# A change to a kernel

A Trainium2 kernel in raw Bass. Each change is traced through the code before it is run; then its result is given, and at the end why.

## The inputs

From the reference program:

~~~python
kernel_name = 'mk_perceiver_d2_seqx_r4_f1c90a'
~~~

The reference program's inputs, by name, type and shape:

~~~text
x: float32 [8, 64, 512]
ctx_1024: float32 [8, 1601, 256]
mask_BxS2_bf1: bool [8, 1601]
L0_xattn_Wq: float32 [512, 512]
L0_xattn_bq: float32 [512]
L0_xattn_Wk: float32 [256, 512]
L0_xattn_bk: float32 [512]
L0_xattn_Wv: float32 [256, 512]
L0_xattn_bv: float32 [512]
L0_xattn_Wkv_dca: float32 [256, 1024]
L0_xattn_bkv_dca: float32 [1024]
L0_xattn_qn_w: float32 [32]
L0_xattn_qn_b: float32 [32]
L0_xattn_kn_w: float32 [32]
L0_xattn_kn_b: float32 [32]
L0_xattn_kn_dca_w: float32 [32]
L0_xattn_kn_dca_b: float32 [32]
L0_xattn_Wo: float32 [512, 512]
L0_xattn_bo: float32 [512]
L0_attn_W_Q: float32 [16, 128, 512]
L0_attn_W_K: float32 [16, 128, 512]
L0_attn_W_V: float32 [16, 128, 512]
L0_attn_W_O: float32 [16, 512, 128]
L0_ffn_gate_w: float32 [8, 512]
L0_ffn_w_up: float32 [1408, 512]
L0_ffn_w_gate: float32 [1408, 512]
L0_ffn_w_down: float32 [512, 1408]
L0_ffn_up_A: float32 [8, 16, 512]
L0_ffn_up_B: float32 [8, 1408, 16]
L0_ffn_gate_A: float32 [8, 16, 512]
L0_ffn_gate_B: float32 [8, 1408, 16]
L0_ffn_down_A: float32 [8, 16, 1408]
L0_ffn_down_B: float32 [8, 512, 16]
L1_xattn_Wq: float32 [512, 2048]
L1_xattn_Wk: float32 [256, 1024]
L1_xattn_Wv: float32 [256, 1024]
L1_xattn_Wo: float32 [2048, 512]
L1_attn_w_qkv: float32 [2560, 512]
L1_attn_w_o: float32 [512, 2048]
L1_ffn_w_up: float32 [1024, 512]
L1_ffn_w_down: float32 [512, 1024]
~~~

## The kernel

This version passes the check below. Parts that the changes do not touch are left out, as marked.

~~~python
from contextlib import ExitStack
import numpy as np
import concourse.bass as bass
import concourse.mybir as mybir
F32 = mybir.dt.float32
F32R = mybir.dt.float32r
BF16 = mybir.dt.bfloat16
U8 = mybir.dt.uint8
U32 = mybir.dt.uint32
ALU = mybir.AluOpType
ACT = mybir.ActivationFunctionType
AX = mybir.AxisListType
P = 128
B, S, D = 8, 64, 512
# ... lines 15 to 17 left out
CC = DKV // P
# ... lines 19 to 24 left out
class Stage:
    held = []
    def __init__(self, nc, name):
        self.nc, self.name, self.stack = nc, name, ExitStack()
# ... lines 29 to 32 left out
    def sb(self, name, shape, dt=F32):
        return self.stack.enter_context(self.nc.sbuf_tensor(f"{self.name}_{name}", shape, dt))
    def psum(self):
        return self.stack.enter_context(self.nc.psum_tensor(f"{self.name}_ps", [P, 8, BANK], F32))
    def sem(self, name):
        Stage.held.append(self.nc.alloc_semaphore(f"{self.name}_{name}"))
        return Stage.held[-1]
class Bank:
    def __init__(self, st, ps, index, uses):
        self.at, self.uses = ps[:, index, :], uses
        self.full, self.free = st.sem(f"full{index}"), st.sem(f"free{index}")
# ... lines 44 to 46 left out
    def wait_full(self, eng, step, use):
        eng.wait_ge(self.full, self.uses * step + use + 1)
        return self.at
    def wait_copied(self, eng, step, use):
        eng.wait_ge(self.free, self.uses * step + use + 2)
class Schedule:
    def __init__(self, steps):
        self.steps, self.part, self.place, self.counts = steps, None, {}, {}
    def begin(self, part):
        self.part = part
    def add(self, name, bank):
# ... lines 58 to 74 left out
class Link:
    def __init__(self, st, name):
        self.sem, self.n = st.sem(name), 0
    def __call__(self, eng, ins):
        ins.then_inc(self.sem, 1)
        self.n += 1
        eng.wait_ge(self.sem, self.n)
# ... lines 82 to 85 left out
class NormTranspose:
    def __init__(self, st, c, ps, banks=(0, 1), transposed=True, apart=False):
        self.c, self.ps, self.banks, self.transposed, self.apart = c, ps, banks, transposed, apart
        self.stats = st.sb("ln_stats", [P, T, 6])
        self.meanvar = st.sb("ln_meanvar", [P, T, 2])
        self.rstd = st.sb("ln_rstd", [P, T])
        self.stats_done = st.sem("ln_stats_done")
        self.meanvar_done = st.sem("ln_meanvar_done")
        self.rstd_done = st.sem("ln_rstd_done")
        self.xn_done = st.sem("ln_xn_done")
        self.flipped = st.sem("ln_flipped")
        self.xT_done = st.sem("ln_xT_done")
# ... lines 98 to 143 left out
class NormSplit(NormTranspose):
    def __init__(self, st, c, ps, banks, xT, apart=False):
        super().__init__(st, c, ps, banks, apart=apart)
        self.xT, self.x_hi, self.x_done = xT, st.sem("ln_x_hi"), st.sem("ln_x_done")
    def turned(self, t):
        src = self.ps[:, self.banks[t], :]
# ... lines 150 to 190 left out
def load_x(nc, c, x):
    with Stage(nc, "load") as st:
        loaded = st.sem("loaded")
# ... lines 194 to 212 left out
class SmallSoftmax:
    def __init__(self, st, scale, mask, groups=T, keys=P):
        self.scale, self.mask, self.groups, self.keys = scale, mask, groups, keys
        self.logits = [st.sb(f"logits{i}", [P, groups, keys]) for i in range(2)]
        self.probs = [st.sb(f"probs{i}", [P, groups, keys]) for i in range(2)]
        self.rowmax = st.sb("rowmax", [P, 2, groups])
        self.rowsum = st.sb("rowsum", [P, 2, groups])
        self.scores_ready = st.sem("scores_ready")
        self.masked = st.sem("masked")
        self.max_done = st.sem("max_done")
        self.shifted = st.sem("shifted")
        self.exp_done = st.sem("exp_done")
        self.sum_done = st.sem("sum_done")
        self.inverse_done = st.sem("inverse_done")
        self.probs_ready = st.sem("probs_ready")
        self.probs_flipped = st.sem("probs_flipped")
# ... lines 229 to 279 left out
        ps = st.psum()
# ... lines 281 to 298 left out
def x0_queries_and_side_keys(nc, c, d, ps, qT, wkv, bk, kn, ctxT, load_context):
    with Stage(nc, "x0a") as st:
        ln = NormTranspose(st, c, ps)
        exact = st.sb("exact", [P, CC, 2, 2, 8 * HD0])
        wq = st.sb("wq", [P, DC, D])
# ... lines 304 to 328 left out
        vec = Link(st, "vec")
# ... lines 330 to 349 left out
        with nc.Block() as block:
            @block.sync
            def _(sp):
                def load(sem, dst, src):
                    sp.dma_start(dst, src).then_inc(sem, 16)
# ... lines 355 to 398 left out
            def _(v):
# ... lines 400 to 431 left out
                weights = [(s, k) for s in range(2) for k in range(CC + 1)]
# ... lines 433 to 585 left out
def x0_main_attention(nc, c, d, ps, qT, wkv, bk, kn, ctxT, y, load_context, y_loaded, load_output, wo, bo, wo_loaded):
    with Stage(nc, "x0b") as st:
# ... lines 588 to 610 left out
        ones = st.sb("ones", [P, 32])
# ... lines 612 to 667 left out
        shifted, exp_done, summed, pv_done = st.sem("shifted"), st.sem("exp_done"), st.sem("summed"), st.sem("pv_done")
# ... lines 669 to 681 left out
        def steps(before, step):
            for e in BEFORE:
                before(e)
            for seq in range(B):
                part = "first" if seq == 0 else "last" if seq == B - 1 else "body"
                for n in range(LAST if part == "last" else TILES):
                    step(part, seq, n)
# ... lines 689 to 1137 left out
HA, HDA = 16, 128
def self_attention_0(nc, c, d):
    with Stage(nc, "a0") as st:
        ps = st.psum()
        wn = [[st.sb(f"wn{u}{k}", [P, D]) for k in range(3)] for u in range(2)]
# ... lines 1143 to 1167 left out
        def window(h, text):
            return [(h + {"W": 1, "N": -1, "F": -1, "V": -1, "O": -2}.get(w[0], 0), w[0], int(w[1:] or 0))
                    for w in text.split()]
        EVEN = "W0 P0 N W1 W2 P1 O F S V G"
        ODD = "W0 P0 N W1 P1 P2 P3 W2 O F S V G"
        STEPS = HA // 2 - 2
# ... lines 1174 to 1181 left out
        for part in ("prologue", "body", "last"):
# ... lines 1183 to 1194 left out
        def wait_full(eng, part, i, name):
            bank, n = sched.find(part, i, name)
            eng.wait_ge(full[bank], n + 1)
            return ps[:, bank, :], free[bank]
        def wait_copied(eng, part, i, name):
            bank, n = sched.find(part, i, name)
            eng.wait_ge(free[bank], n + 2)
        def steps(eng, body):
            body("prologue", 0, 0)
            with eng.Fori(0, STEPS) as i:
                body("body", i, 2 * i + 2)
            body("last", STEPS, HA - 2)
# ... lines 1207 to 1391 left out
HT = HF // P
ALPHA = 2.0
class FirstWeights:
    def __init__(self, st, d):
        self.d = d
        self.wn = [[st.sb(f"wn{u}{k}", [P, D]) for k in range(2)] for u in range(2)]
        self.bn = [[st.sb(f"bn{u}{k}", [P, P]) for k in range(2)] for u in range(2)]
        self.adn = [st.sb(f"adn{u}", [P, P]) for u in range(2)]
        self.wdn = [st.sb(f"wdn{u}", [P, DC, P]) for u in range(2)]
        self.xT = [st.sb(f"xT{i}", [P, DC, B * S], F32R) for i in ("hi", "lo")]
        self.loaded = [st.sem(f"loaded{u}") for u in range(2)]
        self.loaded_d = [st.sem(f"loaded_d{u}") for u in range(2)]
        self.x_hi, self.x_done = st.sem("x_hi"), st.sem("x_done")
    def load(self, sp, u, m):
        d, rows = self.d, bass.ds(m * P, P)
        for k, w in enumerate((d["L0_ffn_w_up"], d["L0_ffn_w_gate"])):
            sp.dma_start(self.wn[u][k][:, :], w[rows, :]).then_inc(self.loaded[u], 16)
        sp.dma_start(self.adn[u][:, :], d["L0_ffn_down_A"][:, :, rows].rearrange("e r h -> (e r) h")
                     ).then_inc(self.loaded[u], 16)
        for k, w in enumerate((d["L0_ffn_up_B"], d["L0_ffn_gate_B"])):
            sp.dma_start(self.bn[u][k][:, :].rearrange("p (e r) -> p e r", e=E),
                         w[:, rows, :].rearrange("e p r -> p e r")).then_inc(self.loaded[u], 16)
# ... lines 1414 to 1418 left out
        ps = st.psum()
# ... lines 1420 to 1427 left out
def ffn_routing(nc, c, d, ps, cb, mk, a0, ad, bdT, first):
    with Stage(nc, "fr") as st:
# ... lines 1430 to 1445 left out
        loaded, loaded_b = st.sem("loaded"), st.sem("loaded_b")
        vec = Link(st, "vec")
# ... lines 1448 to 1454 left out
        with nc.Block() as block:
            @block.sync
            def _(sp):
                for dst, src in ((gw[:, :], d["L0_ffn_gate_w"]), (pick[:, :, :], c.tables["pick"]), (expert[:, :], c.tables["expert"]),
                                 (an[0][:, :], d["L0_ffn_up_A"].rearrange("e r d -> (e r) d")),
                                 (an[1][:, :], d["L0_ffn_gate_A"].rearrange("e r d -> (e r) d"))):
                    sp.dma_start(dst, src).then_inc(loaded, 16)
# ... lines 1462 to 1472 left out
            def _(pe):
                pe.wait_ge(loaded, 80)
# ... lines 1475 to 1533 left out
            def _(v):
# ... lines 1535 to 1553 left out
                v.tensor_tensor(gates, gates, spread(gmax[:, :], S), ALU.subtract).then_inc(exp_in, 1)
# ... lines 1555 to 1557 left out
                v.tensor_tensor(gates, gates, spread(gsum[:, :], S), ALU.mult).then_inc(gates_ready, 1)
                v.wait_ge(loaded, 80)
# ... lines 1560 to 1573 left out
def ffn_hidden(nc, c, d, ps, cb, mk, a0, ad, bdT, first_weights):
    with Stage(nc, "fh") as st:
        split_pair = lambda name, shape: [st.sb(f"{name}{i}", shape, F32R) for i in ("hi", "lo")]
        wn, bn, adn, wdn = first_weights.wn, first_weights.bn, first_weights.adn, first_weights.wdn
        xT, x_hi, x_done = first_weights.xT, first_weights.x_hi, first_weights.x_done
        loaded, loaded_d = first_weights.loaded, first_weights.loaded_d
# ... lines 1580 to 1588 left out
        low = [st.sb(f"low{s}", [P, B * S]) for s in range(2)]
# ... lines 1590 to 1603 left out
        U, G, LOW = ps[:, 2, :], ps[:, 3, :], (ps[:, 4, :], ps[:, 5, :])
        def window(off, text):
            return [(off + {"W": 1, "w": 1, "L": 1, "l": 1, "A": -1}.get(w[0], 0), w[0], int(w[1:] or 0))
                    for w in text.split()]
        TILE = "U0 G0 W0 W1 w0 w1 U1 G1 A0 A1 L l D d"
        STEPS = (HT - 3) // 2
# ... lines 1610 to 1617 left out
        for part in ("prologue", "body", "last"):
# ... lines 1619 to 1628 left out
        def wait_full(eng, part, i, name):
            bank, n = sched.find(part, i, name)
            eng.wait_ge(full[bank], n + 1)
            return ps[:, bank, :], free[bank]
        def wait_copied(eng, part, i, name):
            bank, n = sched.find(part, i, name)
            eng.wait_ge(free[bank], n + 2)
        def steps(eng, body):
            body("prologue", 0, -1)
            with eng.Fori(0, STEPS) as i:
                body("body", i, 2 * i + 1)
            body("last", STEPS, HT - 2)
        def nth_of_parity(part, i, off):
            return (i if part != "prologue" else -1) + (off + 1) // 2
        with nc.Block() as block:
# ... lines 1644 to 1657 left out
            def _(pe):
# ... lines 1659 to 1661 left out
                def body(part, i, first):
                    for off, op, k in plan(part):
                        u, h = (off + 1) % 2, first + off
                        nth = nth_of_parity(part, i, off)
                        if op in "WLD":
                            out, done = wait_free(pe, part, i, (off, op, k))
                            if op == "W" and k == 0:
                                pe.wait_ge(loaded[u], 80 * nth + 80)
# ... lines 1670 to 1701 left out
                for t in range(T):
                    bank = ps[:, (2, 3, 6, 7)[t], :]
                    cols = slice(t * P, (t + 1) * P)
# ... lines 1705 to 1709 left out
                    pe.matmul(bank, low[0][:, cols], bdT[:, :], start=False, stop=True).then_inc(projected, 1)
# ... lines 1711 to 1718 left out
                def body(part, i, first):
                    for off, op, k in plan(part):
                        u, h = (off + 1) % 2, first + off
                        if op in "wld":
                            src, done = wait_full(act, part, i, (off, op.upper(), k))
                        if op == "w":
                            act.activation(wT[u][k][0][:, :], src, ACT.Copy).then_inc(w_hi, 1)
                        if op == "l":
                            act.activation(adT[u][:, :], src[:, 2 * P:3 * P], ACT.Copy).then_inc(w_hi, 1)
                            act.activation(bT[u][0][:, :], src[:, 0:2 * P], ACT.Copy).then_inc(w_hi, 1)
                            if part == "prologue" and h == 0:
                                high_inputs()
                        if op == "d":
                            act.activation(wdT[0][:, bass.ds(h, 1), :].rearrange("p a n -> p (a n)"), src, ACT.Copy
                                           ).then_inc(wd_hi, 1)
                        if op == "U":
                            act.wait_ge(u_ready, 2 * h + k + 1)
                            act.wait_ge(prod_done, 2 * h + k + 1)
                            act.activation(silu[k], U, ACT.Silu).then_inc(silu_done, 1)
                steps(act, body)
            @block.gpsimd
            def _(g_):
                def body(part, i, first):
                    for off, op, k in plan(part):
                        u, h = (off + 1) % 2, first + off
                        if op == "G" and k == 1:
                            hi, lo = (a[:, bass.ds(h, 1), :].rearrange("p a n -> p (a n)") for a in mixed)
                            g_.wait_ge(both_done, h + 1)
                            g_.sem_inc(apart, 1)
                            g_.tensor_copy(hi, both[u][:, :]).then_inc(mixed_hi, 1)
                            g_.wait_ge(mixed_hi, h + 1)
                            g_.sem_inc(apart, 1)
                            split(g_, hi, lo, both[u][:, :]).then_inc(mixed_done, 1)
                steps(g_, body)
            @block.vector
            def _(v):
# ... lines 1755 to 1762 left out
                def body(part, i, first):
                    for off, op, k in plan(part):
# ... lines 1765 to 1781 left out
                        if op == "G":
                            v.wait_ge(silu_done, 2 * h + k + 3)
                            v.wait_ge(g_ready, 2 * h + k + 1)
                            v.tensor_tensor(prod[k], silu[k], G, ALU.mult).then_inc(prod_done, 1)
                            v.wait_ge(prod_done, 2 * h + k + 3)
                            v.tensor_tensor(ch[u][k], prod[k], cb[k][:, :], ALU.mult).then_inc(ch_done, 1)
# ... lines 1788 to 1800 left out
                v.tensor_tensor(low[0][:, :], low[0][:, :], low[1][:, :], ALU.add).then_inc(low_done, 1)
# ... lines 1802 to 1809 left out
OUT_PAIR = 2
# ... lines 1811 to 1813 left out
        ps = st.psum()
# ... lines 1815 to 1829 left out
def x1_queries(nc, c, d, ps, qz, wkT, mask8, load_context, mask_loaded):
    PARTS = H1 // 2
    with Stage(nc, "x1a") as st:
        wq = st.sb("wq", [P, DC, H1 * HD1])
# ... lines 1834 to 1840 left out
        part = lambda i: slice(i * H1 * HD1 // PARTS, (i + 1) * H1 * HD1 // PARTS)
        flips = [Bank(st, ps, 2 + i, 0) for i in range(2)]
        q_banks = [Bank(st, ps, 4 + i, 0) for i in range(2)]
        with nc.Block() as block:
# ... lines 1845 to 1860 left out
            def _(g):
                ln.gpsimd(g)
                g.wait_ge(w_hi, 1)
                split(g, w2[0][:, :, part(0)], w2[1][:, :, part(0)], wq[:, :, part(0)]).then_inc(first_done, 1)
# ... lines 1865 to 1889 left out
            def _(act):
                for bank in (*flips, *q_banks):
                    act.sem_inc(bank.free, 1)
                def high(i):
                    act.wait_ge(wq_loaded[i], 16)
                    act.activation(w2[0][:, :, part(i)], wq[:, :, part(i)], ACT.Copy).then_inc(w_hi, 1)
# ... lines 1896 to 1908 left out
            def _(v):
                ln.vector(v)
                ln.vector_low(v)
                for i in range(1, PARTS):
                    v.wait_ge(w_hi, i + 1)
                    split(v, w2[0][:, :, part(i)], w2[1][:, :, part(i)], wq[:, :, part(i)]).then_inc(w_done, 1)
def x1_attention(nc, c, d, ps, qz, wkT, y, mask8, load_context, y_loaded, mask_loaded):
    with Stage(nc, "x1b") as st:
# ... lines 1917 to 1925 left out
        py = st.sb("py", [P, CC, COLS])
# ... lines 1927 to 1966 left out
        shifted, exp_done, summed = st.sem("shifted"), st.sem("exp_done"), st.sem("summed")
# ... lines 1968 to 1978 left out
        def steps(eng, step):
            for n in range(TILES):
                step("first", 0, 0, n)
            with eng.Fori(0, (B - 2) // 2) as i:
                for par in range(2):
                    for n in range(TILES):
                        step("body", 2 * i + (1 + par), 1 - par, n)
            for n in range(TILES + 22):
                step("last", B - 1, (B - 1) % 2, n)
        with nc.Block() as block:
# ... lines 1989 to 2006 left out
            def _(pe):
# ... lines 2008 to 2031 left out
                def make_output(i, tiles=range(T)):
# ... lines 2033 to 2039 left out
                    last = i == H1 // OUT_PAIR - 1
# ... lines 2041 to 2049 left out
                def step(part, seq, par, n):
# ... lines 2051 to 2060 left out
                    if f is not None:
                        pe.wait_ge(summed, (KT - 1) * (2 * seq + f + 1))
                        pe.wait_ge(rowmax_done, 2 * B if part == "last" and f == 1 else 2 * seq + f + 2)
# ... lines 2064 to 2130 left out
            def _(g_):
                def step(part, seq, par, n):
                    t = lagged(part, n, LAG_SUB)
                    if t is not None and t % KT:
# ... lines 2135 to 2137 left out
                        if kt == 1:
                            g_.wait_ge(sum_flipped, 2 * seq + t // KT + 1)
                            old = ring[0:m, key_slot(par, t - 1, LIFE), :]
                        else:
                            g_.wait_ge(summed, (KT - 1) * (2 * seq + t // KT) + (kt - 1))
                        g_.wait_ge(exp_done, TILES * seq + (t + 1))
                        g_.sem_inc(apart, 1)
                        g_.tensor_tensor(total[half][0:m, :], old, src, ALU.add).then_inc(summed, 1)
                    kt = n - SPLIT_FROM
                    if 0 <= kt < KT:
                        m = size(kt)
                        hi, lo = (a[0:m, kt, :] for a in yv)
                        g_.wait_ge(yv_hi, KT * seq + (kt + 1))
                        split(g_, hi, lo, y[0:m, kt, :]).then_inc(yv_done, 1)
                    if part == "last" and n == FIRST_AT:
                        g_.wait_ge(w_hi, 1)
                        split(g_, *w2[0], wo[0]).then_inc(w_first, 1)
                steps(g_, step)
            @block.vector
            def _(v):
                v.wait_ge(mask_loaded, 2 * B * 16)
                v.tensor_scalar(mask_rows[0:KT * B, :], mask8[:, :], 1.0, BIG, ALU.subtract, ALU.mult).then_inc(mask_ready, 1)
# ... lines 2160 to 2167 left out
                def step(part, seq, par, n):
# ... lines 2169 to 2179 left out
                    if t is not None:
# ... lines 2181 to 2185 left out
                        v.tensor_tensor(slot, slot, ps[0:m, M_BANK, :], ALU.subtract).then_inc(shifted, 1)
                    f = half_at(part, n, 28)
                    if f is not None:
                        inv = inverse[:, f % 2, :]
                        v.wait_ge(sum_flipped, 2 * seq + f + 3)
                        v.tensor_reduce(inv, four(ps[:, X_BANK, :]), AX.X, ALU.add).then_inc(rowsum_done, 1)
# ... lines 2192 to 2199 left out
                    if n < TILES and n % KT:
# ... lines 2201 to 2211 left out
                        v.scalar_tensor_tensor(run[half][0:m, :], ps[0:m, S_BANK + n % 2, :], keymask[0:m, kt:kt + 1],
                                               old, ALU.add, ALU.max).then_inc(max_done, 1)
                    f = half_at(part, n, 13)
                    if f is not None:
                        v.wait_ge(max_flipped, 2 * seq + f + 1)
                        v.tensor_reduce(rowmax[:, f % 2, :], four(ps[:, X_BANK, :]), AX.X, ALU.max).then_inc(rowmax_done, 1)
                    f = half_at(part, n, 30)
                    if f is not None:
                        v.wait_ge(sum_spread, 2 * seq + f + 1)
                        v.wait_ge(out_full, 2 * seq + f + 1)
                        for ch in range(CC):
                            v.wait_ge(out_kept, 2 * (2 * seq + f) + (ch + 1))
                            v.tensor_tensor(py[:, ch, :], out_sb[:, ch, :], ps[:, X_BANK, :], ALU.mult).then_inc(normed, 1)
# ... lines 2225 to 2238 left out
            def _(act):
# ... lines 2240 to 2255 left out
                def step(part, seq, par, n):
# ... lines 2257 to 2281 left out
                    if n < TILES:
# ... lines 2283 to 2287 left out
                        if old is not None:
                            act.wait_ge(p_done, TILES * seq + (old + 1))
                            act.wait_ge(summed, (KT - 1) * (2 * seq + old // KT) + max(old % KT, 1))
# ... lines 2291 to 2315 left out
                    if part == "last" and n == W_AT:
                        high_weights(0)
                    if part == "last" and n == Z_AT:
                        act.wait_ge(out_done, 2 * B + 1)
                        high_rows(0)
                    if part == "last" and n == NEXT_AT:
                        high_rows(1)
                        high_weights(1)
                steps(act, step)
                act.wait_ge(out_done, 2 * B + 2)
                for i in range(2, H1 // OUT_PAIR):
                    act.wait_ge(used, i - 1)
                    high_rows(i)
# ... lines 2329 to 2335 stand in the diff
        wn = [st.sb(f"wn{u}", [P, D]) for u in range(2)]
        won = [st.sb(f"won{u}", [P, DC, P]) for u in range(2)]
# ... lines 2338 to 2372 left out
        def window(off, text):
            return [(off + {"W": 1, "Q": 1, "A": 1, "F": -1, "V": -1, "O": -2}.get(w[0], 0), w[0], int(w[1:] or 0))
                    for w in text.split()]
        HEAD = "W R0 F0 F1 O G S Q N V C"
        INNER = "W R0 F0 F1 O G S Q N V"
        TAIL = "W R0 A0 F0 F1 O G A1 S"
        PAIRS = KVR * PAIRSR
        STEPS = KVR - 1
        def plan(part):
            if part == "prologue":
                return (window(1, "A0 L A1 W X") + window(2, "B") + window(1, "Q") + window(2, "R1 W R0 G S C Q N")
                        + window(3, "W R0 F0 F1 G S Q N V"))
# ... lines 2385 to 2391 stand in the diff
            sched.begin(part)
            fill = 0
            for entry in plan(part):
                for name in fills(*entry):
                    sched.add(name, fill % 4)
                    fill += 1
                if part == "body" and entry in ((2, "B", 0), (1, "Q", 0), (3, "Q", 0)):
# ... lines 2399 to 2403 left out
        def wait_full(eng, part, i, name):
            bank, n = sched.find(part, i, name)
            eng.wait_ge(full[bank], n + 1)
            return ps[:, bank, :], free[bank]
        def wait_copied(eng, part, i, name):
            bank, n = sched.find(part, i, name)
            eng.wait_ge(free[bank], n + 2)
        def head_no(part, i, off):
# ... lines 2412 to 2421 stand in the diff
            def _(sp):
                w = d["L1_attn_w_qkv"]
                def load_query(u, m):
                    sp.dma_start(wn[u][:, :], w[bass.ds(m * P, P), :]).then_inc(wn_loaded[u], 16)
# ... lines 2426 to 2443 left out
                for b in range(2):
                    sp.dma_start(causal[S * b:S * b + S, :], c.tables["causal"][S * b:S * b + S, S * b:S * b + S]
# ... lines 2446 to 2449 left out
                with sp.Fori(0, KVR - 1) as g:
                    sp.wait_ge(kv_done, 2 * g + 2)
                    sp.sem_inc(apart, 1)
                    load_kv(g + 1)
                    for j in range(PAIRSR):
# ... lines 2455 to 2461 stand in the diff
                g_.wait_ge(tables_loaded, 80)
                def body(part, i, first):
                    for off, op, k in plan(part):
                        if op != "R":
                            continue
                        n = rotation_no(part, i, off, k)
                        src = plain[2 if k else off % 2]
                        g_.wait_ge(plain_done, n + 1)
                        first_query = k == 0 and (off + 2) % PAIRSR == 0
# ... lines 2471 to 2478 stand in the diff
                pe.sem_inc(sm.masked, 2)
                def body(part, i, first):
                    for off, op, k in plan(part):
                        u, m, g = off % 2, first + off, head_no(part, i, off)
                        nth = (PAIRSR // 2 * i if part != "prologue" else -2) + (1 + off // 2)
# ... lines 2484 to 2489 left out
                        if op == "W":
                            pe.wait_ge(wn_loaded[u], 16 * nth + 16)
                            pe.sem_inc(apart, 1)
# ... lines 2493 to 2498 stand in the diff
                            for j in range(DC):
# ... lines 2500 to 2555 left out
                        if op == "V":
                            used = [sched.find(part, i, name)[0] for name in fills(off, op, k)]
                            for half in range(2):
                                if sched.find(part, i, (off, "F", half))[0] not in used:
                                    wait_copied(pe, part, i, (off, "F", half))
# ... lines 2561 to 2571 left out
                        if op == "O":
                            pe.wait_ge(z_done, m + 1)
                            pe.wait_ge(wo_done, m + 1)
                            final = part == "last" and off == 1
# ... lines 2576 to 2584 left out
                                      skip_group_check=True)
                steps(pe, body)
# ... lines 2587 to 2599 stand in the diff
                                sm.scalar_exp(act, half, 2 * m + half)
                            continue
                        if op == "V":
# ... lines 2603 to 2610 left out
                        if op == "G":
# ... lines 2612 to 2626 left out
                            act.sem_inc(v_done, 1)
                        if op == "F":
# ... lines 2629 to 2644 stand in the diff
                        if op == "V":
                            for r in range(2):
# ... lines 2647 to 2653 left out
                        if op in "WG":
                            src, done = wait_full(v, part, i, (off, op, k))
                            hi_done, lo_done, (hi, lo) = {"W": (wT_hi, wT_done, wT[u]), "G": (wo_hi, wo_done, woT[u])}[op]
# ... lines 2657 to 2669 left out
                        if op == "R":
# ... lines 2671 to 2673 left out
                            v.tensor_tensor(crossed[:, :], src, sine[:, :], ALU.mult).then_inc(done, 1)
# ... lines 2675 to 2682 left out
                        if op == "N":
                            for half in range(2):
                                sm.vector_after_exp(v, half, 2 * m + half)
                steps(v, body)
                for t in range(T):
                    v.wait_ge(projected, t + 1)
                    v.tensor_tensor(c.X[:, t, :], c.X[:, t, :], ps[:, 4 + t, :], ALU.add)
HI = 1024
# ... lines 2691 to 2736 stand in the diff
        xqT = [st.sb(f"xqT{i}", [P, 8, P], BF16) for i in range(2)]
        h = [st.sb(f"h{i}", [P, HI]) for i in range(2)]
        hT = [st.sb(f"hT{i}", [P, 8, P], F32R) for i in ("hi", "lo")]
# ... lines 2740 to 2746 stand in the diff
        rescale = st.sem("rescale")
        xq_ready, xq_flipped, xqT_done = st.sem("xq_ready"), st.sem("xq_flipped"), st.sem("xqT_done")
        product_ready, up_read, down_read = st.sem("product_ready"), st.sem("up_read"), st.sem("down_read")
        h_ready, h_flipped, h_hi, h_done = st.sem("h_ready"), st.sem("h_flipped"), st.sem("h_hi"), st.sem("h_done")
        W, Y = ps[:, 2:4, :], ps[:, 6:8, :]
# ... lines 2752 to 2756 left out
        with nc.Block() as block:
            @block.gpsimd
            def _(g):
                ln.gpsimd(g)
                for t in range(T):
                    rows = slice(t * P, (t + 1) * P)
                    g.wait_ge(x_hi, t + 1)
                    split(g, xT[0][:, :, rows], xT[1][:, :, rows], c.xT[:, :, rows]).then_inc(x_done, 1)
# ... lines 2765 to 2773 stand in the diff
                        for j in range(4):
                            col = m * D + j * P if k == 0 else j * HI + m * P
                            mm = pe.transpose(out[:, j * P:(j + 1) * P], wq[k][:, col:col + P], identb[:, :])
                        mm.then_inc(w_full, 1)
# ... lines 2778 to 2803 left out
                def multiply(n):
# ... lines 2805 to 2817 left out
                    for o in range(1 if down else 2):
                        for j in range(chunks):
                            rhs = wT[1][:, j, :] if down else wT[0][:, j, o * BANK:(o + 1) * BANK]
                            mm = pe.matmul(Y[:, o, :], xqT[n % 2][:, j, :], rhs, start=(j == 0), stop=(j == chunks - 1))
                        if not down:
# ... lines 2823 to 2836 stand in the diff
                    transform(n)
                    if n == 4:
                        flip_weights(1)
# ... lines 2840 to 2843 left out
            def _(act):
                def copy_weights(k):
                    for m in range(8):
                        n = 8 * k + m
                        act.wait_ge(w_full, n + 1)
                        src = ps[:, 4 + n % 2, :].bitcast(BF16)[:, 0:4 * P].rearrange("p (j n) -> p j n", n=P)
                        dst = wT[0][:, :, m * P:(m + 1) * P] if k == 0 else wT[1][:, m, :].rearrange("p (j n) -> p j n", n=P)
                        act.activation(dst, src, ACT.Copy).then_inc(w_free, 1)
# ... lines 2852 to 2865 left out
                def hidden(n):
# ... lines 2867 to 2870 left out
                    for o in range(2):
                        part = h[t % 2][:, o * BANK:(o + 1) * BANK]
                        act.wait_ge(product_ready, 2 * n + o + 1)
                        if t >= 2:
                            act.wait_ge(h_flipped, 2 * (t - 2) + o + 1)
# ... lines 2876 to 2888 stand in the diff
                    high(n)
                    if n == 4:
                        copy_weights(1)
                    flipped(n - 1)
                    hidden(n - 1)
# ... lines 2894 to 2904 stand in the diff
                    if down:
                        for o in range(2):
# ... lines 2907 to 2915 left out
                    vec(v, v.tensor_reduce(s[:, 0:1], raw, AX.X, ALU.max, apply_absolute_value=True))
# ... lines 2917 to 2919 left out
                    v.tensor_scalar(x, raw, s[:, 1:2], ROUND, ALU.mult, ALU.add).then_inc(walsh_read, 1)
# ... lines 2921 to 2926 left out
                    back = v.tensor_scalar(s[:, 2:3], s[:, 0:1], wscale[:, down:down + 1], 1.0 / LEVELS, ALU.mult, ALU.mult)
                    if down:
                        vec(v, back)
                    else:
                        back.then_inc(rescale, 1)
                def finish(n):
                    t, down = items[n]
                    if down:
# ... lines 2935 to 2952 stand in the diff
LAYERS = [cross_attention_0, self_attention_0, expert_ffn, cross_attention_1, self_attention_1_and_ffn]
def constants():
# ... lines 2955 to 2969 left out
    hadamard = np.ones((1, 1), np.float32)
    while hadamard.shape[0] < P:
        hadamard = np.block([[hadamard, hadamard], [hadamard, -hadamard]])
    return {"cosine": rotary(np.cos), "sine": rotary(np.sin), "turn": turn, "hadamard": hadamard, "causal": causal, "pick": pick, "expert": expert, "identity": np.eye(P, dtype=np.float32), "side_mask": side}
class Chip:
    def __init__(self, sb, tables):
        self.X = sb("X", [P, T, D])
        self.xn = sb("xn", [P, T, D])
        self.xT = sb("xT", [P, DC, B * S])
        self.ident = sb("ident", [P, P])
        self.minus_half = sb("minus_half", [P, 16])
        self.tables = tables
# ... lines 2982 to 3011 left out
~~~

## The check

Each version is built for the chip and then run in the instruction-level simulator with its race detector on. The run must end, and the outputs must be finite and agree with the reference within bounds. A version can fail by a data race, a semaphore race, a deadlock, NaN or inf, wrong values, a read of memory that it has not written, or a refusal by the build. The simulator fills memory that was never written with NaN and refuses most reads of bytes that still belong to an earlier tile. The race detector takes semaphore waits and drains, with what follows from them, as order. Queue order serves between TensorE's matmuls and transposes, except in the row-tile case below; on another engine it does not order a compute instruction's write after an earlier compute instruction's read, whatever the distance. It also counts as data races, when nothing orders them, two engines on one PSUM bank and 32-partition quadrant, reads included; two matmuls from different row tiles of one tiling mode into one bank and quadrant; and two Pool instructions in which different Q7 cores both read or both write the same 16 partitions, the cores being counted from each operand's start partition. A wait on an engine's compute instruction covers its earlier compute instructions. Most reads of SBUF or PSUM bytes last written under another tensor's name are refused, padding included.

## Change 1, to the kernel above

~~~diff
--- before.py
+++ after.py
@@ -2329,7 +2329,7 @@
                     high_weights(i)
 HR, KVR, HDR = 32, 4, 64
 PAIRSR = HR // KVR // 2
-def self_attention_1(nc, c, d, load_after, gpsimd_after, scalar_after):
+def self_attention_1(nc, c, d, ternary):
     with Stage(nc, "a1") as st:
         ps = st.psum()
         split_pair = lambda name, shape: [st.sb(f"{name}{i}", shape, F32R) for i in ("hi", "lo")]
@@ -2385,7 +2385,7 @@
             if part == "body":
                 return (window(0, INNER) + window(1, TAIL) + window(2, "B") + window(1, "Q N") + window(2, "R1")
                         + window(1, "V") + window(2, HEAD) + window(3, INNER))
-            return window(0, INNER) + window(1, "R0 F0 F1 O G S N V") + window(2, "F0 F1 O V") + window(3, "O")
+            return [(0, "Z", 0)] + window(0, INNER) + window(1, "R0 F0 F1 O G S N V") + window(2, "F0 F1 O V") + window(3, "O")
         fills = lambda off, op, k: [] if op in "LXNO" else [(off, op, 0), (off, op, 1)] if op in "SV" else [(off, op, k)]
         sched = Schedule(STEPS)
         for part in ("prologue", "body", "last"):
@@ -2412,10 +2412,13 @@
             return (i if part != "prologue" else -1) + (off + 2) // PAIRSR
         def rotation_no(part, i, off, k):
             return (1 + PAIRSR) * head_no(part, i, off) + (0 if k else 1 + (off + 2) % PAIRSR)
-        def steps(eng, body):
+        def steps(eng, body, between=None):
             body("prologue", 0, -2)
-            with eng.Fori(0, STEPS) as i:
+            if between is not None:
+                between(eng)
+            with eng.Fori(0, STEPS - 1) as i:
                 body("body", i, PAIRSR * i + 2)
+            body("body", STEPS - 1, PAIRSR * (STEPS - 1) + 2)
             body("last", STEPS, PAIRS - 2)
         with nc.Block() as block:
             @block.sync
@@ -2455,7 +2458,6 @@
                         reload(j % 2, PAIRSR * g + (j + 2))
                 for j in range(2):
                     reload(j, PAIRS - 2 + j)
-                load_after(sp)
             @block.gpsimd
             def _(g_):
                 ln.gpsimd(g_)
@@ -2471,8 +2473,8 @@
                         g_.wait_ge(rotated, n if first_query else n + 1)
                         g_.sem_inc(apart, 1)
                         g_.tensor_tensor(straight[k][:, :], src[:, :], cosine[:, :], ALU.mult).then_inc(straight_done, 1)
-                steps(g_, body)
-                gpsimd_after(g_)
+                steps(g_, body, ternary.load)
+                ternary.make_signs(g_)
             @block.tensor
             def _(pe):
                 pe.sem_inc(sm.probs_flipped, 2)
@@ -2493,6 +2495,8 @@
                             for j in range(DC):
                                 mm = pe.transpose(out[:, j * P:(j + 1) * P], wn[u][:, j * P:(j + 1) * P], c.ident[:, :])
                             mm.then_inc(done, 1)
+                        if op == "Z":
+                            ternary.spread_sums(pe, out).then_inc(done, 1)
                         if op == "G":
                             pe.wait_ge(won_loaded[u], 16 * nth + 16)
                             pe.sem_inc(apart, 1)
@@ -2587,13 +2591,17 @@
             @block.scalar
             def _(act):
                 def body(part, i, first):
+                    summed = 0
                     for off, op, k in plan(part):
                         u, m, g = off % 2, first + off, head_no(part, i, off)
+                        if part == "body" and isinstance(i, int) and op in "ON" and summed < 2 * ternary.CHUNKS:
+                            ternary.sum_chunk(act, summed)
+                            summed += 1
                         if op == "L":
                             ln.scalar(act)
                         if op == "X":
                             ln.scalar_exact(act)
-                        if op in "LXNOR":
+                        if op in "LXNORZ":
                             continue
                         if op == "S":
                             for half in range(2):
@@ -2629,16 +2637,26 @@
                             act.sem_inc(sm.probs_flipped, 1)
                             act.activation(pT[k][:, :], src[:, 0:T * S], ACT.Copy).then_inc(done, 1)
                 steps(act, body)
-                scalar_after(act)
             @block.vector
             def _(v):
                 for sem in (*free, rotated):
                     v.sem_inc(sem, 1)
                 v.memset(zeros[:, :].bitcast(F32), 0.0).then_inc(zeroed, 1)
                 ln.vector(v)
+                v.memset(ternary.ones[:, :], 1.0).then_inc(ternary.ones_done, 1)
                 def body(part, i, first):
+                    quantised = 0
                     for off, op, k in plan(part):
                         u, m, g = off % 2, first + off, head_no(part, i, off)
+                        if op == "Z":
+                            src, done = wait_full(v, part, i, (off, op, k))
+                            v.tensor_reduce(ternary.wscale[:, :], src[:, 0:2 * ternary.CHUNKS].rearrange("p (k m) -> p k m", k=2),
+                                            AX.X, ALU.add).then_inc(done, 1)
+                            wait_copied(v, part, i, (off, op, k))
+                            ternary.halves(v)
+                        if part == "last" and (off, op, k) in ((-1, "F", 0), (-2, "O", 0), (1, "Q", 0), (0, "F", 0)):
+                            ternary.quantise_chunk(v, quantised)
+                            quantised += 1
                         if op == "L":
                             ln.vector_low(v)
                             v.wait_ge(tables_loaded, 80)
@@ -2691,46 +2709,75 @@
 LEVELS = 127.0
 ROUND = 1.5 * 2.0 ** 23
 FLOOR = 1e-5
+class TernaryWeights:
+    CHUNKS = 4
+    def __init__(self, st, c, d):
+        self.c, self.d = c, d
+        self.wn = [st.sb(f"wn{k}", [P, 4096]) for k in range(2)]
+        self.wq = [st.sb(f"wq{k}", [P, 4096], BF16) for k in range(2)]
+        self.hada = st.sb("hada", [P, P])
+        self.signed = [st.sb(f"signed{i}", [P, 4, P], F32R) for i in range(8)]
+        self.ones = st.sb("ones", [P, P])
+        self.wsum = st.sb("wsum", [P, 2, self.CHUNKS])
+        self.wscale = st.sb("wscale", [P, 2])
+        self.half = st.sb("half", [P, 2, 2])
+        self.low = st.sb("low", [P, 4096], BF16)
+        self.vec = Link(st, "tvec")
+        self.loaded, self.hada_loaded = [st.sem(f"loaded{k}") for k in range(2)], st.sem("hada_loaded")
+        self.signs_done, self.sums_done, self.ones_done = st.sem("signs_done"), st.sem("sums_done"), st.sem("ones_done")
+        self.compared, self.quantised = st.sem("compared"), st.sem("quantised")
+    def load(self, g):
+        d = self.d
+        g.dma_start(self.hada[:, :], self.c.tables["hadamard"]).then_inc(self.hada_loaded, 16)
+        g.dma_start(self.wn[0][:, :].rearrange("p (t n) -> p t n", n=D), d["L1_ffn_w_up"].rearrange("(t p) n -> p t n", p=P)
+                    ).then_inc(self.loaded[0], 16)
+        g.dma_start(self.wn[1][:, :].rearrange("p (t n) -> p t n", n=HI), d["L1_ffn_w_down"].rearrange("(t p) n -> p t n", p=P)
+                    ).then_inc(self.loaded[1], 16)
+    def make_signs(self, g):
+        g.wait_ge(self.hada_loaded, 16)
+        for j in range(4):
+            for m in range(4):
+                sign = -1.0 if bin(m & j).count("1") % 2 else 1.0
+                for neg in range(2):
+                    g.tensor_scalar(self.signed[j + 4 * neg][:, m, :], self.hada[:, :], -sign if neg else sign, None, ALU.mult
+                                    ).then_inc(self.signs_done, 1)
+    def sum_chunk(self, act, n):
+        k, m = divmod(n, self.CHUNKS)
+        cols = slice(1024 * m, 1024 * m + 1024)
+        act.wait_ge(self.loaded[k], 16)
+        if k:
+            act.wait_ge(self.sums_done, n - self.CHUNKS + 1)
+        act.activation(self.low[:, cols], self.wn[k][:, cols], ACT.Abs, accum_out=self.wsum[:, k, m:m + 1]
+                       ).then_inc(self.sums_done, 1)
+    def spread_sums(self, pe, out):
+        pe.wait_ge(self.ones_done, 1)
+        pe.wait_ge(self.sums_done, 2 * self.CHUNKS)
+        return pe.matmul(out[:, 0:2 * self.CHUNKS], self.ones[:, :], self.wsum[:, :, :].rearrange("p k m -> p (k m)"),
+                         start=True, stop=True)
+    def halves(self, v):
+        vec = self.vec
+        vec(v, v.tensor_scalar(self.wscale[:, :], self.wscale[:, :], 1.0 / (HI * D), FLOOR, ALU.mult, ALU.max))
+        v.tensor_scalar(self.half[:, 0, :], self.wscale[:, :], 0.5, None, ALU.mult)
+        vec(v, v.tensor_scalar(self.half[:, 1, :], self.wscale[:, :], -0.5, None, ALU.mult))
+    def quantise_chunk(self, v, m, n=1024):
+        cols = slice(n * m, n * m + n)
+        v.tensor_scalar(self.low[:, cols], self.wn[0][:, cols], self.half[:, 1, 0:1], None, ALU.is_lt
+                        ).then_inc(self.compared, 1)
+        v.wait_ge(self.compared, m + 1)
+        v.scalar_tensor_tensor(self.wq[0][:, cols], self.wn[0][:, cols], self.half[:, 0, 0:1], self.low[:, cols],
+                               ALU.is_gt, ALU.subtract).then_inc(self.quantised, 1)
 def self_attention_1_and_ffn(nc, c, d):
     with Stage(nc, "fw") as st:
-        wn = [st.sb(f"wn{k}", [P, 4096]) for k in range(2)]
-        hada = st.sb("hada", [P, P])
-        signed = [st.sb(f"signed{i}", [P, 4, P], F32R) for i in range(8)]
-        wsum = st.sb("wsum", [P, 2])
-        scrap = st.sb("scrap", [P, 4096], BF16)
-        loaded, hada_loaded = [st.sem(f"loaded{k}") for k in range(2)], st.sem("hada_loaded")
-        signs_done, sums_done = st.sem("signs_done"), st.sem("sums_done")
-        def load(sp):
-            sp.dma_start(hada[:, :], c.tables["hadamard"]).then_inc(hada_loaded, 16)
-            sp.dma_start(wn[0][:, :].rearrange("p (t n) -> p t n", n=D), d["L1_ffn_w_up"].rearrange("(t p) n -> p t n", p=P)
-                         ).then_inc(loaded[0], 16)
-            sp.dma_start(wn[1][:, :].rearrange("p (t n) -> p t n", n=HI), d["L1_ffn_w_down"].rearrange("(t p) n -> p t n", p=P)
-                         ).then_inc(loaded[1], 16)
-        def make_signs(g):
-            g.wait_ge(hada_loaded, 16)
-            for j in range(4):
-                for m in range(4):
-                    sign = -1.0 if bin(m & j).count("1") % 2 else 1.0
-                    for neg in range(2):
-                        g.tensor_scalar(signed[j + 4 * neg][:, m, :], hada[:, :], -sign if neg else sign, None, ALU.mult
-                                        ).then_inc(signs_done, 1)
-        def sum_weights(act):
-            for k in range(2):
-                act.wait_ge(loaded[k], 16)
-                if k:
-                    act.wait_ge(sums_done, k)
-                act.activation(scrap[:, :], wn[k][:, :], ACT.Abs, accum_out=wsum[:, k:k + 1]).then_inc(sums_done, 1)
-        self_attention_1(nc, c, d, load, make_signs, sum_weights)
-        ternary_ffn(nc, c, d, wn, signed, wsum, loaded, signs_done, sums_done, scrap)
-def ternary_ffn(nc, c, d, wn, signed, wsum, loaded, signs_done, sums_done, low):
+        weights = TernaryWeights(st, c, d)
+        self_attention_1(nc, c, d, weights)
+        ternary_ffn(nc, c, d, weights)
+def ternary_ffn(nc, c, d, weights):
     with Stage(nc, "tf") as st:
         ps = st.psum()
-        wq = [st.sb(f"wq{k}", [P, 4096], BF16) for k in range(2)]
+        wn, wq, low, signed, signs_done = weights.wn, weights.wq, weights.low, weights.signed, weights.signs_done
+        wscale, half = weights.wscale, weights.half
         wT = [st.sb("wupT", [P, 4, HI], BF16), st.sb("wdownT", [P, 8, D], BF16)]
         identb = st.sb("identb", [P, P], BF16)
-        ones = st.sb("ones", [P, P])
-        wscale = st.sb("wscale", [P, 2])
-        half = st.sb("half", [P, 2, 2])
         xT = [st.sb(f"xT{i}", [P, DC, B * S], F32R) for i in ("hi", "lo")]
         xh = st.sb("xh", [P, HI])
         xq = [st.sb(f"xq{i}", [P, HI], BF16) for i in range(2)]
@@ -2740,7 +2787,7 @@
         stat = st.sb("stat", [P, T, 2, 4])
         ln = NormTranspose(st, c, ps)
         vec = Link(st, "vec")
-        constants_ready, sums_spread = st.sem("constants_ready"), st.sem("sums_spread")
+        constants_ready = st.sem("constants_ready")
         quantised, w_full, w_free = st.sem("quantised"), st.sem("w_full"), st.sem("w_free")
         x_hi, x_done = st.sem("x_hi"), st.sem("x_done")
         walsh_full, walsh_read = st.sem("walsh_full"), st.sem("walsh_read")
@@ -2765,9 +2812,12 @@
             @block.tensor
             def _(pe):
                 def flip_weights(k):
-                    pe.wait_ge(quantised, k + 1)
+                    if k:
+                        pe.wait_ge(quantised, 1)
                     for m in range(8):
                         n = 8 * k + m
+                        if not k:
+                            pe.wait_ge(weights.quantised, m // 2 + 1)
                         if n >= 2:
                             pe.wait_ge(w_free, n - 1)
                         out = ps[:, 4 + n % 2, :].bitcast(BF16)
@@ -2823,14 +2873,12 @@
                             mm.then_inc(product_ready, 1)
                     if down:
                         mm.then_inc(product_ready, 2)
-                pe.wait_ge(constants_ready, 2)
-                pe.wait_ge(sums_done, 2)
-                pe.matmul(ps[:, 6, 0:2], ones[:, :], wsum[:, :], start=True, stop=True).then_inc(sums_spread, 1)
+                pe.wait_ge(constants_ready, 1)
+                flip_weights(0)
                 ln.tensor(pe)
                 pe.wait_ge(signs_done, 32)
                 transform(0)
                 transform(1)
-                flip_weights(0)
                 pe.wait_ge(w_free, 8)
                 multiply(0)
                 for n in range(2, len(items)):
@@ -2876,13 +2924,13 @@
                         act.activation(part, Y[:, o, :], ACT.Relu, scale=stat[:, t, 0, 2:3]).then_inc(up_read, 1)
                         act.wait_ge(up_read, 2 * t + o + 1)
                         act.activation(part, part, ACT.Square).then_inc(h_ready, 1)
+                copy_weights(0)
                 for t in range(T):
                     act.wait_ge(ln.flipped, t + 1)
                     act.activation(c.xT[:, :, t * P:(t + 1) * P],
                                    ps[:, ln.banks[t % 2], :].rearrange("p (k n) -> p k n", k=DC), ACT.Copy).then_inc(ln.xT_done, 1)
                     act.wait_ge(ln.xT_done, t + 1)
                     act.activation(xT[0][:, :, t * P:(t + 1) * P], c.xT[:, :, t * P:(t + 1) * P], ACT.Copy).then_inc(x_hi, 1)
-                copy_weights(0)
                 flipped(0)
                 hidden(0)
                 for n in range(2, len(items)):
@@ -2894,11 +2942,11 @@
                 flipped(len(items) - 1)
             @block.vector
             def _(v):
-                def quantise_weights(k):
-                    vec(v, v.tensor_scalar(low[:, :], wn[k][:, :], half[:, 1, k:k + 1], None, ALU.is_lt))
-                    v.scalar_tensor_tensor(wq[k][:, :], wn[k][:, :], half[:, 0, k:k + 1], low[:, :],
+                def quantise_down():
+                    vec(v, v.tensor_scalar(low[:, :], wn[1][:, :], half[:, 1, 1:2], None, ALU.is_lt))
+                    v.scalar_tensor_tensor(wq[1][:, :], wn[1][:, :], half[:, 0, 1:2], low[:, :],
                                            ALU.is_gt, ALU.subtract).then_inc(quantised, 1)
-                    v.wait_ge(quantised, k + 1)
+                    v.wait_ge(quantised, 1)
                 def transform(n):
                     t, down = items[n]
                     norm = float(1.0 / np.sqrt(np.float32(width(down))))
@@ -2935,18 +2983,12 @@
                         v.wait_ge(product_ready, 2 * n + 2)
                         v.scalar_tensor_tensor(c.X[:, t, :], ps[:, 6, :], stat[:, t, 1, 2:3], c.X[:, t, :], ALU.mult, ALU.add
                                                ).then_inc(down_read, 1)
-                v.memset(ones[:, :], 1.0).then_inc(constants_ready, 1)
                 v.tensor_copy(identb[:, :], c.ident[:, :]).then_inc(constants_ready, 1)
                 ln.vector(v)
-                v.wait_ge(sums_spread, 1)
-                vec(v, v.tensor_scalar(wscale[:, :], ps[:, 6, 0:2], 1.0 / (HI * D), FLOOR, ALU.mult, ALU.max))
-                v.tensor_scalar(half[:, 0, :], wscale[:, :], 0.5, None, ALU.mult)
-                vec(v, v.tensor_scalar(half[:, 1, :], wscale[:, :], -0.5, None, ALU.mult))
-                quantise_weights(0)
                 for n in range(len(items)):
                     transform(n)
                     if n == 1:
-                        quantise_weights(1)
+                        quantise_down()
                     if n >= 1:
                         finish(n - 1)
                 finish(len(items) - 1)
~~~

### Trace

1. Hunks in order.
- `self_attention_1` takes `ternary` in place of three callbacks.
- `plan("last")` gains a leading `(0, "Z", 0)`, so each later fill of that part moves one bank round 0-3.
- `steps` gets `between`, loops `STEPS - 1` trips and unrolls the final body with an int `i`.
- SP loses `load_after`; Pool runs `ternary.load` between prologue and body, and `make_signs` last.
- PE gains op Z: matmul into `out`, increment of `done`.
- ACT gains `sum_chunk` at O and N of the unrolled body, skips Z and loses `scalar_after`.
- DVE gains the `ones` memset, op Z and four `quantise_chunk` calls.
- `TernaryWeights` owns wn, wq, hada, signed, ones, wsum, wscale, half, low and their semaphores.
- In `ternary_ffn` the sum matmul, `ones`, `sums_spread` and the first quantisation go; PE runs `flip_weights(0)` first, ACT runs `copy_weights(0)` first, and `quantise_down` handles wq[1].

2. Loop split. KVR = 4, STEPS = 3, PAIRSR = 32 // 4 // 2 = 4, PAIRS = 16. The loop gives i = 0, 1 with first = 2, 6; the unrolled call gives i = 2, first = 10; last has i = 3, first = 14. This is the earlier sequence. `sched.find` sits in left-out lines, but it already receives ints for prologue and last. SP's own loops do not use `steps`. The counts are unchanged.

3. Do eight sums run? ACT tests `part == "body" and isinstance(i, int) and op in "ON"`. INNER gives O, N; TAIL gives O; "Q N" gives N; HEAD gives O, N; INNER gives O, N. That is 2+1+1+2+2 = 8 = 2 * CHUNKS. The loop variable should not be a Python int, and the prologue is excluded by name. n = 0..3 gives k = 0, columns 0..4095; n = 4..7 gives k = 1.

4. `sum_chunk` inputs. `act.wait_ge(self.loaded[k], 16)` matches one DMA per semaphore. Those DMAs are issued from Pool after its prologue, so no ACT instruction has to come first. `low` is overwritten from n = 4 on: chunk n waits sums_done >= n - 3, which is chunk n - 4's increment on the same in-order engine, over the same columns. wsum columns are disjoint. wsum holds 8 fp32, all written before use.

5. Op Z on PE. `spread_sums` waits ones_done 1 (the DVE memset, after `ln.vector`) and sums_done 8. Could it deadlock? Z opens "last", while ACT issues its eighth chunk within the final body, which needs nothing from PE's last part; DVE likewise reaches Z only after its body. No cycle appears. The matmul is [128,128] fp32 by [128,8] fp32 into 8 columns of one bank, a legal form. `start=True` clears that bank only; output accumulators stand in banks 4 to 7 (`ps[:, 4 + t, :]`). The assignment of `out, done` for Z on PE lies in lines 2484 to 2489, left out; nothing printed contradicts it.

6. Op Z on DVE. `wait_full` uses full >= n + 1; the reduction of [P,2,4] along X writes wscale [P,2] and increments free; `wait_copied` waits free >= n + 2, with the initial one from `v.sem_inc(sem, 1)`. So wscale has landed before `halves` reads it. `halves` links the in-place scaling, then writes half[:,0] and half[:,1]; the second `vec` wait covers both writes, a wait on an engine's instruction covering earlier ones. The divisor HI * D = 524288 equals 128 * 4096.

7. Bank shift. Old last: W0 R1 F2 F3 G0 S1,2 Q3 V0,1 R2 F3 F0 G1 S2,3 V0,1 F2 F3 V0,1. New: Z0 W1 R2 F3 F0 G1 S2,3 Q0 V1,2 R3 F0 F1 G2 S3,0 V1,2 F3 F0 V1,2. Is a wait lost where V skips `wait_copied` for an F bank in `used`? First V: F banks 3, 0 against 1, 2: both waited for. Second: F0 is in 0 (waited), F1 in 1, which is V's first bank, so waiting for that bank to be free means F1 was copied. Third: 3, 0 against 1, 2: both waited for. S now wraps to 3,0; the printed code finds each half by name, not by a two-bank slice. How left-out lines index S is unseen.

For its bank, each PE fill waits only on consumers of earlier fills, and every consumer walks the same plan, so the shift brings no cycle. All fills go through `sched`, so each use number stays consistent.

8. `quantise_chunk` count. In last: (-1,F,0) from INNER, (-2,O,0) from INNER, (1,Q,0) from INNER, (0,F,0) from the next window. Once each: m = 0..3, all after Z. O at -1, 0, 1 and F at 1 do not match.

9. Chunk ordering. DVE overwrites `low` after ACT wrote it: ACT sums_done 8, PE wait, full, DVE wait_full close that across engines. wn[0] is ordered by the same chain, since ACT waited loaded[0]. Compare writes `low`; `v.wait_ge(self.compared, m + 1)` closes the read-after-write. Columns are disjoint between chunks. The result is (w > half) - (w < -half), as before.

10. Handoff to `flip_weights(0)`. For k = 0, col = m*512 + j*128, so m = 0, 1 lie in chunk 0, and m = 6, 7 in chunk 3; the wait m // 2 + 1 gives 1..4. identb: `constants_ready` now has one increment and PE waits 1. No other wait on it is printed.

11. FFN order. PE flips n = 0..7 into banks 4, 5, from n = 2 waiting w_free >= n - 1; ACT copies first and increments w_free. Then PE does `ln.tensor`, ACT the xT copies; both sides agree, so no cross-wait. `pe.wait_ge(w_free, 8)` still precedes `multiply(0)`. For k = 1, PE waits the local quantised 1, met by `quantise_down` once, issued at DVE n = 1 while PE asks at n = 4.

12. `quantise_down` overwrites `low`, which the four chunks read on DVE. The removed wait on quantised might expose a write after read, since queue order is no order there. Between them lie DVE's `vec` links in `transform(0)` and `transform(1)`, whose waits cover every earlier DVE instruction. wn[1] is ordered through loaded[1] on ACT and the Z chain; half[:,1,1:2] through `tvec`. This closes.

13. Signs: hada_loaded 16, 32 increments, PE waits 32. Pool reads and writes start at partition 0, so each Q7 core keeps its own partitions.

14. Space. wq adds 16 KiB per partition during attention, plus small tensors; the attention total cannot be formed. Against the Trainium skill's SBUF page, about 208 KiB usable, the owned tensors come to about 74 KiB, which leaves room but proves nothing.

15. Forecast. No printed line gives a failure. The riskiest access is DVE's write into `low` after ACT's sums, closed by `pe.wait_ge(self.sums_done, 2 * self.CHUNKS)` and the Z bank's full semaphore. Residual risks are SBUF space and the unseen lines for `out` and S after the bank shift. A pass is expected.

Verdict before the run: it passes the check (chance of passing: 77 in 100).

### Result

The version passed the check.

## Why change 1 passed

A near version deadlocked:

~~~text
DeadlockException: Deadlock detected!
simulate(): machine quiescent with 32 timeline(s) still parked — deadlock:
  core 0 I-26429: parked on SemWait { wait: SyncWait { sync_type: semaphore, id: 166, ant_name: Some("tf_x_hi"), wait_mode: sem_ge_imm, wait_value: Some(1), wait_reg: None }, receive_overhead_ns: 35 }
  core 0 I-26474: parked on SemWait { wait: SyncWait { sync_type: semaphore, id: 108, ant_name: Some("fw_quantised"), wait_mode: sem_ge_imm, wait_value: Some(4), wait_reg: None }, receive_overhead_ns: 12 }
[cut]
~~~

From that version to this one:

~~~diff
--- before.py
+++ after.py
@@ -2655,5 +2655,5 @@
                             wait_copied(v, part, i, (off, op, k))
                             ternary.halves(v)
-                        if part == "last" and (off, op) in ((0, "F"), (0, "O"), (0, "Q"), (1, "F")) and k == 0:
+                        if part == "last" and (off, op, k) in ((-1, "F", 0), (-2, "O", 0), (1, "Q", 0), (0, "F", 0)):
                             ternary.quantise_chunk(v, quantised)
                             quantised += 1
~~~

The easiest break was the count of quantised chunks. PE's `flip_weights(0)` runs `pe.wait_ge(weights.quantised, m // 2 + 1)`, so m = 6 and 7 need 4. Only `quantise_chunk` increments that semaphore, once per matching entry of `plan("last")`.

By the offsets in `window`, F and V get -1, O gets -2, and W, Q and A get +1. The part therefore holds (-1,F,0), (-2,O,0) and (1,Q,0) from the first window, and (0,F,0) from the second. The tuple test in this version meets each of these once, all after Z, so the count reaches 4.

The near version listed `(0, "F"), (0, "O"), (0, "Q"), (1, "F")` with `k == 0`. Q in the last part stands only at offset 1, so three entries matched and the count stopped at 3. Its message shows `fw_quantised` parked at `wait_value: Some(4)`, which is m = 6.

`tf_x_hi` parked at 1 is likely Pool's `g.wait_ge(x_hi, t + 1)`: ACT runs `copy_weights(0)` before it raises x_hi and needs PE's flips, and `ln.tensor(pe)` follows the same flips. The rule is plain semaphore counting, from the code and the message. The new order of reads and writes on `low` holds through the Z chain, the `compared` waits and, before `quantise_down`, the `vec` links.

On a chip. No chip run of this version is shown, and a pass in the simulator leaves that open.

The trace in hindsight. The forecast was right. Step 8 decided it: four matches, once each, and step 10 set them against the waits 1 to 4. Step 3's eight sums recount correctly, as do step 7's banks. Step 14 is false in "about 74 KiB": the listed tensors take 74,808 bytes per partition, about 73 KiB. Step 15 names the write into `low` as the riskiest access; the near run shows that the chunk count was a place where it did break. The pass settles the doubts on SBUF space and on the unseen lines for `out` and for S after the bank shift, in the simulator. Steps 2, 5 and 7 leaned on left-out lines and said so in part: `sched.find`, Z's `out, done`, and the indexing of S. Step 4's "no ACT instruction has to come first" is unsupported: Pool's prologue, which precedes the loads, waits on `plain_done` and `rotated`, whose producers are not all printed; nothing hung on it, since ACT's own prologue precedes its sums.

To carry over. When work is hung on entries of a plan, expand the plan with its offsets and count the matches against the largest value that the consumer waits for.
